# Re-scheduling the start-up phase (key/value projection, first weight splits, first routing rows) and the tail of the last FFN across the engines

A Trainium2 kernel in raw Bass, reviewed for correctness before it was run.

## The reference

~~~python
import numpy as np
import jax
import jax.numpy as jnp
def _softmax(x, axis=-1):
    return jax.nn.softmax(x, axis=axis)
def _gelu(x):
    return jax.nn.gelu(x, approximate=True)
def _silu(x):
    return jax.nn.silu(x)
def _sigmoid(x):
    return jax.nn.sigmoid(x)
def _layernorm(x, axis=-1, eps=1e-05):
    m = jnp.mean(x, axis=axis, keepdims=True)
    v = jnp.var(x, axis=axis, keepdims=True)
    return (x - m) / jnp.sqrt(v + eps)
def _scatter_add(tgt, idx, src, axis=0):
    return tgt.at[idx].add(src)
def _segment_sum(src, seg, n):
    return jax.ops.segment_sum(src, seg, n)
kernel_name = 'mk_xattn_ffn_d2_seqx_r8_1c0767'
def setup_inputs(seed: int=0):
    np.random.seed(seed)
    _w = jnp.asarray
    def _rec_inputs():
        import jax
        import jax.numpy as jnp
        _rk = jax.random.key(seed)
        x = -7.109e-05 + 0.9999 * jax.random.normal(jax.random.fold_in(_rk, 1), (4, 256, 256), jnp.float32)
        _lenS = 256 - jax.random.randint(jax.random.fold_in(_rk, 7), (4,), 0, max(1, 256 // 4) + 1, jnp.int32)
        _lenS2 = 256 - jax.random.randint(jax.random.fold_in(_rk, 8), (4,), 0, max(1, 256 // 4) + 1, jnp.int32)
        _ctx_512P = jax.random.normal(jax.random.fold_in(_rk, 11), (4, 16, 64), jnp.float32)
        _ctx_512c = jax.random.dirichlet(jax.random.fold_in(_rk, 511), 0.3 * jnp.ones((16,), jnp.float32), (4, 256))
        _ctx_512t = jnp.einsum('bsk,bkd->bsd', _ctx_512c, _ctx_512P)
        _ctx_512t = _ctx_512t * jax.lax.rsqrt(jnp.mean(jnp.square(_ctx_512t)) + 1e-12) * 0.953939
        ctx_512 = 2.81802e-05 + 1.00001 * (_ctx_512t + 0.3 * jax.random.normal(jax.random.fold_in(_rk, 611), (4, 256, 64), jnp.float32))
        _validS = jnp.arange(256)[None, :] < _lenS[:, None]
        _validS2 = jnp.arange(256)[None, :] < _lenS2[:, None]
        _causal = jnp.tril(jnp.ones((256, 256), dtype=bool))
        mask_SxS2_bk1 = jnp.broadcast_to(_validS2[0:1, :], (256, 256))
        mask_BxS2_bf0 = jnp.logical_not(jnp.ones((4, 256), dtype=bool))
        return (x, ctx_512, mask_SxS2_bk1, mask_BxS2_bf0)
    x, ctx_512, mask_SxS2_bk1, mask_BxS2_bf0 = _rec_inputs()
    def _L0_xattn_setup():
        import jax, jax.numpy as jnp
        import numpy as np
        EPS = 1e-06
        IMAGE_DIMS = 256
        key = jax.random.key(seed)
        k1, k2, k3 = jax.random.split(key, 3)
        B, I, J, D = (16, 256, 256, 64)
        p = jax.random.normal(k1, (B, I, J), dtype=jnp.float32)
        k_v = jax.random.normal(k2, (B, J, D), dtype=jnp.float32)
        W_k = jax.random.normal(k3, (D, D), dtype=jnp.float32) * (1.0 / np.sqrt(D))
        b_k = jnp.zeros((D,), dtype=jnp.float32)
        ln_gamma = jnp.ones((J,), dtype=jnp.float32)
        ln_beta = jnp.zeros((J,), dtype=jnp.float32)
        return {'p': p, 'k_v': k_v, 'W_k': W_k, 'b_k': b_k, 'ln_gamma': ln_gamma, 'ln_beta': ln_beta}
    _L0_xattn_all = _L0_xattn_setup()
    _L0_xattn_in = {k: v for k, v in _L0_xattn_all.items() if k in ('W_k', 'b_k', 'ln_gamma', 'ln_beta')}
    del _L0_xattn_all
    def _L0_ffn_setup():
        import jax, jax.numpy as jnp
        import numpy as np
        from jax import lax
        DIM = 256
        E = 8
        K = 2
        RANK = 32
        CAP_FACTOR = 1.25
        def gelu(x):
            return jax.nn.gelu(x, approximate=False)
        def _moe_forward(x, gate_w, w1, b1, w2, b2, wd, wu, sw1, sb1, sw2, sb2, swd, swu):
            B, S, D = x.shape
            T = B * S
            cap = max(1, int(T * CAP_FACTOR / E))
            xt = x.reshape(T, D)
            logits = xt @ gate_w
            probs_full = jax.nn.softmax(logits, axis=-1)
            top_p, top_i = lax.top_k(probs_full, K)
            out = jnp.zeros_like(xt)
            for k in range(K):
                e = top_i[:, k]
                w = top_p[:, k]
                onehot = jax.nn.one_hot(e, E, dtype=jnp.int32)
                pos_all = jnp.cumsum(onehot, axis=0) - 1
                pos = jnp.take_along_axis(pos_all, e[:, None], axis=1)[:, 0]
                keep = pos < cap
                pos_c = jnp.where(keep, pos, cap)
                buf = jnp.zeros((E, cap, D), x.dtype).at[e, pos_c].set(xt * keep[:, None].astype(x.dtype), mode='drop')
                h = gelu(jnp.einsum('ecd,edf->ecf', buf, w1) + b1[:, None, :])
                y = jnp.einsum('ecf,efd->ecd', h, w2) + b2[:, None, :]
                a = jnp.einsum('ecr,erd->ecd', gelu(jnp.einsum('ecd,edr->ecr', buf, wd)), wu)
                y = y + a
                tok = y[e, jnp.minimum(pos_c, cap - 1)]
                out = out + tok * keep[:, None].astype(x.dtype) * w[:, None]
            sh = gelu(xt @ sw1 + sb1) @ sw2 + sb2
            sh = sh + gelu(xt @ swd) @ swu
            out = out + 0.2 * sh
            return out.reshape(B, S, D)
        key = jax.random.key(seed)
        ks = jax.random.split(key, 16)
        s = 0.02
        d, h = (DIM, 4 * DIM)
        inp = {'x': jax.random.normal(ks[0], (4, 256, d), dtype=jnp.float32), 'gate_w': jax.random.normal(ks[1], (d, E), dtype=jnp.float32) * s, 'w1': jax.random.normal(ks[2], (E, d, h), dtype=jnp.float32) * s, 'b1': jnp.zeros((E, h), dtype=jnp.float32), 'w2': jax.random.normal(ks[3], (E, h, d), dtype=jnp.float32) * s, 'b2': jnp.zeros((E, d), dtype=jnp.float32), 'wd': jax.random.normal(ks[4], (E, d, RANK), dtype=jnp.float32) * s, 'wu': jax.random.normal(ks[5], (E, RANK, d), dtype=jnp.float32) * s, 'sw1': jax.random.normal(ks[6], (d, h), dtype=jnp.float32) * s, 'sb1': jnp.zeros((h,), dtype=jnp.float32), 'sw2': jax.random.normal(ks[7], (h, d), dtype=jnp.float32) * s, 'sb2': jnp.zeros((d,), dtype=jnp.float32), 'swd': jax.random.normal(ks[8], (d, RANK), dtype=jnp.float32) * s, 'swu': jax.random.normal(ks[9], (RANK, d), dtype=jnp.float32) * s}
        return inp
    _L0_ffn_all = _L0_ffn_setup()
    _L0_ffn_in = {k: v for k, v in _L0_ffn_all.items() if k in ('gate_w', 'w1', 'b1', 'w2', 'b2', 'wd', 'wu', 'sw1', 'sb1', 'sw2', 'sb2', 'swd', 'swu')}
    del _L0_ffn_all
    def _L1_xattn_setup():
        import jax, jax.numpy as jnp
        import numpy as np
        B, S, H = (8, 256, 64)
        key = jax.random.key(seed)
        kq, kk, kqc, kwq, kwk = jax.random.split(key, 5)
        q = jax.random.normal(kq, (B, S, H), dtype=jnp.float32)
        k = jax.random.normal(kk, (B, S, H), dtype=jnp.float32)
        qc_score = jax.random.uniform(kqc, (B, S, S), dtype=jnp.float32)
        attn_mask = jnp.triu(jnp.ones((S, S), dtype=bool), k=1)
        key_padding_mask = jnp.zeros((B, S), dtype=bool)
        scale = 1.0 / np.sqrt(H)
        Wq = jax.random.normal(kwq, (H, H), dtype=jnp.float32) * scale
        Wk = jax.random.normal(kwk, (H, H), dtype=jnp.float32) * scale
        bq = jnp.zeros((H,), dtype=jnp.float32)
        bk = jnp.zeros((H,), dtype=jnp.float32)
        return {'q': q, 'k': k, 'attn_mask': attn_mask, 'key_padding_mask': key_padding_mask, 'qc_score': qc_score, 'Wq': Wq, 'bq': bq, 'Wk': Wk, 'bk': bk}
    _L1_xattn_all = _L1_xattn_setup()
    _L1_xattn_in = {k: v for k, v in _L1_xattn_all.items() if k in ('Wq', 'bq', 'Wk', 'bk')}
    del _L1_xattn_all
    def _L1_ffn_setup():
        import jax, jax.numpy as jnp
        import numpy as np
        HIDDEN = 256
        INTER = 688
        LUT_SIZE = 16
        def _ghost_linear(x, idx, lut):
            w = lut[idx]
            return jnp.einsum('bsh,oh->bso', x, w)
        key = jax.random.key(seed)
        k_x, k_lut, k_g, k_u, k_d = jax.random.split(key, 5)
        x = jax.random.normal(k_x, (2, 512, HIDDEN), dtype=jnp.float32)
        lut = jax.random.normal(k_lut, (LUT_SIZE,), dtype=jnp.float32) * 0.02
        gate_idx = jax.random.randint(k_g, (INTER, HIDDEN), 0, LUT_SIZE, dtype=jnp.int32)
        up_idx = jax.random.randint(k_u, (INTER, HIDDEN), 0, LUT_SIZE, dtype=jnp.int32)
        down_idx = jax.random.randint(k_d, (HIDDEN, INTER), 0, LUT_SIZE, dtype=jnp.int32)
        return {'x': x, 'lut': lut, 'gate_idx': gate_idx, 'up_idx': up_idx, 'down_idx': down_idx}
    _L1_ffn_all = _L1_ffn_setup()
    _L1_ffn_in = {k: v for k, v in _L1_ffn_all.items() if k in ('lut', 'gate_idx', 'up_idx', 'down_idx')}
    del _L1_ffn_all
    return {'x': x, 'ctx_512': ctx_512, 'mask_SxS2_bk1': mask_SxS2_bk1, 'mask_BxS2_bf0': mask_BxS2_bf0, 'L0_xattn_W_k': _L0_xattn_in['W_k'], 'L0_xattn_b_k': _L0_xattn_in['b_k'], 'L0_xattn_ln_gamma': _L0_xattn_in['ln_gamma'], 'L0_xattn_ln_beta': _L0_xattn_in['ln_beta'], 'L0_ffn_gate_w': _L0_ffn_in['gate_w'], 'L0_ffn_w1': _L0_ffn_in['w1'], 'L0_ffn_b1': _L0_ffn_in['b1'], 'L0_ffn_w2': _L0_ffn_in['w2'], 'L0_ffn_b2': _L0_ffn_in['b2'], 'L0_ffn_wd': _L0_ffn_in['wd'], 'L0_ffn_wu': _L0_ffn_in['wu'], 'L0_ffn_sw1': _L0_ffn_in['sw1'], 'L0_ffn_sb1': _L0_ffn_in['sb1'], 'L0_ffn_sw2': _L0_ffn_in['sw2'], 'L0_ffn_sb2': _L0_ffn_in['sb2'], 'L0_ffn_swd': _L0_ffn_in['swd'], 'L0_ffn_swu': _L0_ffn_in['swu'], 'L1_xattn_Wq': _L1_xattn_in['Wq'], 'L1_xattn_bq': _L1_xattn_in['bq'], 'L1_xattn_Wk': _L1_xattn_in['Wk'], 'L1_xattn_bk': _L1_xattn_in['bk'], 'L1_ffn_lut': _L1_ffn_in['lut'], 'L1_ffn_gate_idx': _L1_ffn_in['gate_idx'], 'L1_ffn_up_idx': _L1_ffn_in['up_idx'], 'L1_ffn_down_idx': _L1_ffn_in['down_idx']}
def reference(x, ctx_512, mask_SxS2_bk1, mask_BxS2_bf0, L0_xattn_W_k, L0_xattn_b_k, L0_xattn_ln_gamma, L0_xattn_ln_beta, L0_ffn_gate_w, L0_ffn_w1, L0_ffn_b1, L0_ffn_w2, L0_ffn_b2, L0_ffn_wd, L0_ffn_wu, L0_ffn_sw1, L0_ffn_sb1, L0_ffn_sw2, L0_ffn_sb2, L0_ffn_swd, L0_ffn_swu, L1_xattn_Wq, L1_xattn_bq, L1_xattn_Wk, L1_xattn_bk, L1_ffn_lut, L1_ffn_gate_idx, L1_ffn_up_idx, L1_ffn_down_idx):
    import jax
    import jax.numpy as jnp
    def _L0_xattn_ref(p, k_v, W_k, b_k, ln_gamma, ln_beta):
        import jax, jax.numpy as jnp
        import numpy as np
        EPS = 1e-06
        IMAGE_DIMS = 256
        kv = k_v @ W_k.T + b_k
        out = jnp.einsum('bij,bjd->bid', p, kv)
        scale = IMAGE_DIMS ** (-0.5)
        sim = jnp.einsum('bid,bjd->bij', out, kv) * scale
        mu = jnp.mean(sim, axis=-1, keepdims=True)
        var = jnp.var(sim, axis=-1, keepdims=True)
        sim = (sim - mu) * jax.lax.rsqrt(var + EPS) * ln_gamma + ln_beta
        attn = jax.nn.softmax(sim, axis=-1)
        return attn
    def _L0_ffn_ref(x, gate_w, w1, b1, w2, b2, wd, wu, sw1, sb1, sw2, sb2, swd, swu):
        import jax, jax.numpy as jnp
        import numpy as np
        from jax import lax
        DIM = 256
        E = 8
        K = 2
        RANK = 32
        CAP_FACTOR = 1.25
        def gelu(x):
            return jax.nn.gelu(x, approximate=False)
        def _moe_forward(x, gate_w, w1, b1, w2, b2, wd, wu, sw1, sb1, sw2, sb2, swd, swu):
            B, S, D = x.shape
            T = B * S
            cap = max(1, int(T * CAP_FACTOR / E))
            xt = x.reshape(T, D)
            logits = xt @ gate_w
            probs_full = jax.nn.softmax(logits, axis=-1)
            top_p, top_i = lax.top_k(probs_full, K)
            out = jnp.zeros_like(xt)
            for k in range(K):
                e = top_i[:, k]
                w = top_p[:, k]
                onehot = jax.nn.one_hot(e, E, dtype=jnp.int32)
                pos_all = jnp.cumsum(onehot, axis=0) - 1
                pos = jnp.take_along_axis(pos_all, e[:, None], axis=1)[:, 0]
                keep = pos < cap
                pos_c = jnp.where(keep, pos, cap)
                buf = jnp.zeros((E, cap, D), x.dtype).at[e, pos_c].set(xt * keep[:, None].astype(x.dtype), mode='drop')
                h = gelu(jnp.einsum('ecd,edf->ecf', buf, w1) + b1[:, None, :])
                y = jnp.einsum('ecf,efd->ecd', h, w2) + b2[:, None, :]
                a = jnp.einsum('ecr,erd->ecd', gelu(jnp.einsum('ecd,edr->ecr', buf, wd)), wu)
                y = y + a
                tok = y[e, jnp.minimum(pos_c, cap - 1)]
                out = out + tok * keep[:, None].astype(x.dtype) * w[:, None]
            sh = gelu(xt @ sw1 + sb1) @ sw2 + sb2
            sh = sh + gelu(xt @ swd) @ swu
            out = out + 0.2 * sh
            return out.reshape(B, S, D)
        return _moe_forward(x, gate_w, w1, b1, w2, b2, wd, wu, sw1, sb1, sw2, sb2, swd, swu)
    def _L1_xattn_ref(q, k, attn_mask, key_padding_mask, qc_score, Wq, bq, Wk, bk):
        import jax, jax.numpy as jnp
        import numpy as np
        B, S, H = (8, 256, 64)
        qp = jnp.einsum('bsh,oh->bso', q, Wq) + bq
        kp = jnp.einsum('bth,oh->bto', k, Wk) + bk
        scaling = jnp.asarray(float(H) ** (-0.5), dtype=qp.dtype)
        scores = jnp.einsum('bsh,bth->bst', qp, kp) * scaling
        scores = scores * qc_score
        mask = attn_mask[None, :, :] | key_padding_mask[:, None, :]
        scores = jnp.where(mask, -jnp.inf, scores)
        return jax.nn.softmax(scores, axis=-1)
    def _L1_ffn_ref(x, lut, gate_idx, up_idx, down_idx):
        import jax, jax.numpy as jnp
        import numpy as np
        HIDDEN = 256
        INTER = 688
        LUT_SIZE = 16
        def _ghost_linear(x, idx, lut):
            w = lut[idx]
            return jnp.einsum('bsh,oh->bso', x, w)
        gate = _ghost_linear(x, gate_idx, lut)
        up = _ghost_linear(x, up_idx, lut)
        h = jax.nn.silu(gate) * up
        return _ghost_linear(h, down_idx, lut)
    x = x + _L0_xattn_ref(_layernorm(x, axis=-1), ctx_512, L0_xattn_W_k, L0_xattn_b_k, L0_xattn_ln_gamma, L0_xattn_ln_beta)
    x = x + _L0_ffn_ref(_layernorm(x, axis=-1), L0_ffn_gate_w, L0_ffn_w1, L0_ffn_b1, L0_ffn_w2, L0_ffn_b2, L0_ffn_wd, L0_ffn_wu, L0_ffn_sw1, L0_ffn_sb1, L0_ffn_sw2, L0_ffn_sb2, L0_ffn_swd, L0_ffn_swu)
    x = x + _L1_xattn_ref(ctx_512, ctx_512, mask_SxS2_bk1, mask_BxS2_bf0, _layernorm(x, axis=-1), L1_xattn_Wq, L1_xattn_bq, L1_xattn_Wk, L1_xattn_bk)
    x = x + _L1_ffn_ref(_layernorm(x, axis=-1), L1_ffn_lut, L1_ffn_gate_idx, L1_ffn_up_idx, L1_ffn_down_idx)
    return x
_drawn_inputs = setup_inputs
def setup_inputs(seed=0):
    import zlib
    import numpy as np
    out = dict(_drawn_inputs(seed))
    spreads = {'L0_xattn_b_k': (0.0, 2.0),
     'L0_xattn_ln_gamma': (1.0, 0.6),
     'L0_xattn_ln_beta': (0.0, 0.8),
     'L0_ffn_b1': (0.0, 0.8),
     'L0_ffn_b2': (0.0, 0.317),
     'L0_ffn_sb1': (0.0, 0.8),
     'L0_ffn_sb2': (0.0, 0.374),
     'L1_xattn_bq': (0.0, 2.0),
     'L1_xattn_bk': (0.0, 2.0)}
    factors = {'ctx_512': 2.878,
     'L0_xattn_W_k': 8.0,
     'L0_ffn_wd': 8.0,
     'L0_ffn_wu': 8.0,
     'L0_ffn_swd': 8.0,
     'L0_ffn_swu': 8.0,
     'L1_xattn_Wq': 2.961,
     'L1_xattn_Wk': 2.982}
    for name, (base, spread) in spreads.items():
        noise = np.random.default_rng([zlib.crc32(name.encode()), seed]).standard_normal(out[name].shape)
        drawn = base * np.exp(spread * noise) if base else spread * noise
        out[name] = jnp.asarray(drawn.astype(out[name].dtype))
    for name, factor in factors.items():
        out[name] = (out[name] * factor).astype(out[name].dtype)
    return out
~~~

## The kernel before

This version passed the check below.

Parts that the change does not touch are left out, as marked.

~~~python
from contextlib import ExitStack
import concourse.bass as bass
from concourse import mybir
F32 = mybir.dt.float32
F32R = mybir.dt.float32r
BF16 = mybir.dt.bfloat16
I32 = mybir.dt.int32
U32 = mybir.dt.uint32
U8 = mybir.dt.uint8
ALU = mybir.AluOpType
ACT = mybir.ActivationFunctionType
AX = mybir.AxisListType
P = 128
B, S, D = 4, 256, 256
NTOK = B * S
T = NTOK // P
HT = T // 2
DK = D // P
H = 64
E, TOPK, RANK = 8, 2, 32
HID = 1024
CAP = int(NTOK * 1.25 / E)
SLOTS = TOPK * CAP
NF = HID // P
STEPS = NF + 1
UNITS = E + 2
UTOK = NTOK // 2
WSTEP = 512
AHEAD = 6
LAG = 2
RING = 3
INTER, LUTN = 688, 16
NG = -(-INTER // P)
LASTG = INTER - (NG - 1) * P
GATE0, UP0, DOWN0 = 0, DK * INTER, 2 * DK * INTER
LUTW = DOWN0 + NG * D
JOB_W = (1216, 832, 832, 832, LUTW - 1216 - 3 * 832)
JOB_AT = tuple(sum(JOB_W[:n]) for n in range(5))
JOBS, JW = len(JOB_W), max(JOB_W)
LOOP_AT = JOB_AT[1] - JOB_W[1]
SHARE = 3
EARLY = 5
JOPS = 2 * LUTN + 2
BIG = 1.0e6
LOWEST = -3.4028235e38
CONSTS = 8 + E
ROW = D + TOPK
def program(nc, t):
    xbuf = t["xbuf"]
    ctx = ExitStack()
    with ctx:
        def sb(name, shape, dt=F32):
            return ctx.enter_context(nc.sbuf_tensor(name, shape, dt))
        def sem(name):
            return ctx.enter_context(nc.semaphore(name))
# ... lines 56 to 129 left out
        hb = [ctx.enter_context(nc.psum_tensor(f"hb{i}", [P, 512], F32)) for i in range(RING)]
        yb = [ctx.enter_context(nc.psum_tensor(f"yb{i}", [P, 512], F32)) for i in range(2)]
        tb = [ctx.enter_context(nc.psum_tensor(f"tb{i}", [P, 512], F32)) for i in range(2)]
        rb = ctx.enter_context(nc.psum_tensor("rb", [P, 512], F32))
# ... lines 134 to 235 left out
        def _(sp):
            for b in range(B):
                sp.dma_start(x[:, 2 * b:2 * b + 2, :],
                             t["x"][b].rearrange("(i p) d -> p i d", p=P)).then_inc(x_in[b], 16)
                if b == 0:
                    sp.dma_start(ctxT[:, :], t["ctxT"]).then_inc(ctx_in, 16)
                    sp.dma_start(projw[:, :, :], t["projw"]).then_inc(ctx_in, 16)
            sp.dma_start(gamma[:, :], t["gamma"]).then_inc(ln_in, 16)
            sp.dma_start(beta[:, :], t["beta"]).then_inc(ln_in, 16)
            sp.dma_start(gate_w[:, :, :], t["gate_w"].rearrange("(k p) e -> p k e", p=P)).then_inc(gate_in, 16)
            for q in range(3):
                sp.dma_start(raw[:, 3 * q:3 * q + 3, :], third(0, q)).then_inc(raw_in[q], 16)
# ... lines 248 to 258 left out
            def refill(u, src):
                for q in range(3):
                    sp.wait_ge(w_lo_ok, (u - 1) * STEPS + 3 * q + 3)
                    sp.dma_start(raw[:, 3 * q:3 * q + 3, :], third(src, q)).then_inc(raw_in[q], 16)
            def load_rows(u, turn, reused=True):
                rows = t["xbuf"][u - 1, :, :]
                sp.wait_ge(scattered, 16 * T * TOPK)
# ... lines 266 to 304 left out
        def _(gp):
            gp.memset(zeros[:, :], 0.0).then_inc(zero_ok, 1)
            gp.memset(ident[:, :], 0.0).then_inc(raw_consts, 1)
            gp.memset(before[:, :], 1.0).then_inc(raw_consts, 1)
            gp.memset(ones[:, :], 1.0).then_inc(consts_ok, 1)
            gp.memset(minus_half[:, :], -0.5).then_inc(consts_ok, 1)
            gp.memset(xg[:, :, 2, :], 0.0).then_inc(consts_ok, 1)
            gp.memset(round_of[:, 0, 0:1], 1.0).then_inc(raw_consts, 1)
            gp.memset(round_of[:, 0, 1:2], 0.0).then_inc(raw_consts, 1)
            gp.memset(round_of[:, 1:3, 0:1], 0.0).then_inc(raw_consts, 1)
            gp.memset(round_of[:, 1:3, 1:2], 1.0).then_inc(raw_consts, 1)
            for e in range(E):
                gp.memset(expert_no[:, e:e + 1], float(e)).then_inc(consts_ok, 1)
            gp.wait_ge(raw_consts, 6)
            gp.memset(round_of[0:CAP - P, 1, 0:1], 1.0).then_inc(consts_ok, 1)
            gp.memset(round_of[0:CAP - P, 1, 1:2], 0.0).then_inc(consts_ok, 1)
            gp.memset(gate_parts[:, :, :].bitcast(F32), 0.0).then_inc(consts_ok, 1)
            gp.affine_select(out=ident[:, :], in_=ident[:, :], compare_op=ALU.not_equal, fill=1.0,
                             base=0, pattern=[[-1, P]], channel_multiplier=1).then_inc(consts_ok, 1)
            gp.affine_select(out=before[:, :], in_=before[:, :], compare_op=ALU.is_gt, fill=0.0,
                             base=0, pattern=[[1, P]], channel_multiplier=-1).then_inc(consts_ok, 1)
            gp.wait_ge(consts_ok, CONSTS)
            gp.memset(lowrank[H:P, :].bitcast(F32), 0.0).then_inc(ones_row, 1)
            gp.wait_ge(ones_row, 1)
            gp.memset(lowrank[H:H + 1, :].bitcast(F32), 1.0).then_inc(ones_row, 1)
            gp.wait_ge(ones_row, 2)
            done = {"vare": 0}
            def inv_std(stage, b, eps):
                ts = slice(2 * b, 2 * b + 2)
                gp.wait_ge(mv_ok[stage], 2 * b + 2)
                gp.tensor_scalar(vare[:, stage, ts], mv[:, stage, ts, 1], eps, None, ALU.add).then_inc(vare_ok, 1)
                done["vare"] += 1
                gp.wait_ge(vare_ok, done["vare"])
                gp.tensor_tensor(rstd[:, stage, ts], vare[:, stage, ts], minus_half[:, :], ALU.pow)\
                    .then_inc(rstd_ok[stage], 1)
            def split_lo(j, slot):
                gp.wait_ge(w_hi_ok, j + 1)
                gp.tensor_tensor(w_lo[:, slot, :], raw[:, slot, :], w_hi[:, slot, :].bitcast(F32), ALU.subtract)\
                    .then_inc(w_lo_ok, 1)
            def gain(b):
                gp.wait_ge(sm_in, 2 * b + 2)
                both = exp_rows(0, b)
                gp.tensor_tensor(both, both, gamma[:, :].unsqueeze(1).broadcast_to([P, 2, S]), ALU.mult)\
                    .then_inc(gain_ok, 1)
            for b in range(B):
                inv_std(0, b, 1e-5)
            gp.wait_ge(ln_in, 32)
            for j in range(5):
                split_lo(j, j)
            inv_std(1, 0, S * 1e-6)
            gain(0)
            inv_std(1, 1, S * 1e-6)
            gain(1)
            inv_std(1, 2, S * 1e-6)
            gain(2)
            inv_std(1, 3, S * 1e-6)
            gain(3)
            inv_std(2, 0, 1e-5)
            inv_std(2, 1, 1e-5)
            split_lo(5, 5)
            inv_std(2, 2, 1e-5)
            inv_std(2, 3, 1e-5)
            for j in range(6, STEPS):
                split_lo(j, j)
            gp.wait_ge(xbuf_zero, 32)
            rows = t["xbuf"].rearrange("e s d -> (e s) d")
            def scatter(tile):
                for k in range(TOPK):
                    gp.indirect_dma_start(rows, bass.IndirectOffsetOnAxis(ap=put_i[:, tile, k:k + 1], axis=0),
                                          xn[:, tile, :], None, bounds_check=E * SLOTS - 1, oob_is_err=False)\
                        .then_inc(scattered, 16)
            for half in range(2):
                gp.wait_ge(put_ok, half + 1)
                gp.wait_ge(wtok_ok, half + 1)
                for tile in range(HT * half, HT * half + HT):
                    scatter(tile)
            gp.wait_ge(w_lo_ok, STEPS + SHARE)
            for j in range(STEPS + SHARE, STEPS + AHEAD):
                split_lo(j, j % STEPS)
            def unit(u):
                for s in range(STEPS):
                    split_lo(u * STEPS + s + AHEAD, (s + AHEAD) % STEPS)
            unit(1)
            with gp.Fori(2, E - 1, 2) as u:
# ... lines 389 to 391 left out
            for s in range(STEPS - AHEAD):
                split_lo((E + 1) * STEPS + s + AHEAD, s + AHEAD)
            gp.wait_ge(get_ok, 2)
            gp.wait_ge(shared_read, 2)
# ... lines 396 to 403 left out
            for tile, k in ((0, 0), (1, 0), (2, 0), (0, 1), (1, 1), (3, 0), (2, 1), (3, 1)):
                get(tile, k)
            inv_std(3, 0, 1e-5)
            for tile, k in ((4, 0), (5, 0), (6, 0)):
                get(tile, k)
            inv_std(3, 1, 1e-5)
            get(4, 1)
            inv_std(4, 0, 1e-5)
            for tile, k in ((5, 1), (7, 0), (6, 1), (7, 1)):
                get(tile, k)
            for n in range(B * NG):
                gp.wait_ge(prod_ok, n + 1)
                r = n % RING
                gp.tensor_tensor(h_lo[:, r, 0:S], h32[:, r, 0:S], h_hi[:, r, 0:S].bitcast(F32), ALU.subtract)\
                    .then_inc(g_lo_ok, 1)
                if n == 1:
                    inv_std(4, 1, 1e-5)
                elif n == 3:
                    inv_std(3, 2, 1e-5)
                elif n == 4:
                    inv_std(3, 3, 1e-5)
                elif n == 8:
                    inv_std(4, 2, 1e-5)
                elif n == 12:
                    inv_std(4, 3, 1e-5)
        @block.tensor
        def _(pe):
            pe.wait_ge(ctx_in, 32)
            for n in range(2):
                pe.matmul(hb[n][0:H, :], projw[:, 0, :], ctxT[:, n * 512:(n + 1) * 512], start=True, stop=True)\
                    .then_inc(proj_mm, 1)
            for j in range(T):
                mm = pe.matmul(rb[:, j * H:(j + 1) * H], ctxT[:, j * P:(j + 1) * P], projw[:, 0, :],
                               start=True, stop=True)
            mm.then_inc(proj_mm, 1)
            pe.wait_ge(consts_ok, CONSTS)
            def transpose_p(b):
                pe.wait_ge(p_ok, 2 * b + 2)
                if b >= 2:
                    pe.wait_ge(pT_sb, b - 1)
                for i in range(2):
                    for k in range(2):
                        mm = pe.transpose(tb[b % 2][:, k * S + i * P:k * S + (i + 1) * P],
                                          xn[:, 2 * b + i, k * P:(k + 1) * P], ident[:, :])
                mm.then_inc(pT_mm, 1)
            def mix(b):
                pe.wait_ge(pT_sb, b + 1)
                pe.wait_ge(proj_sb, 3)
                if b >= 2:
                    pe.wait_ge(outT_sb, b - 1)
                for k in range(2):
                    mm = pe.matmul(yb[b % 2][0:H, 0:S], kv[:, 2 * b + k, :], pT[:, b % 2, k, :],
                                   start=(k == 0), stop=(k == 1))
                mm.then_inc(outT_mm, 1)
                pe.wait_ge(outT_sb, b + 1)
                if b == RING:
                    pe.wait_ge(sm_in, 2)
                for i in range(2):
                    mm = pe.matmul(hb[b % RING][:, i * S:(i + 1) * S], outT[:, b % 2, i * P:(i + 1) * P],
                                   kvT[:, b * S:(b + 1) * S], start=True, stop=True)
                mm.then_inc(sim_mm, 1)
            transpose_p(0)
            transpose_p(1)
            mix(0)
            transpose_p(2)
            mix(1)
            transpose_p(3)
            mix(2)
            mix(3)
            pe.wait_ge(pT_sb, B)
            pe.wait_ge(outT_sb, B)
            for w, bank in ((1, tb), (2, yb)):
                for n in range(2):
                    pe.matmul(bank[n][0:H, :], projw[:, w, :], ctxT[:, n * 512:(n + 1) * 512],
                              start=True, stop=True).then_inc(qk_mm, 1)
            def score(b):
                pe.wait_ge(qk_sb, 4)
                if b == 3:
                    pe.wait_ge(sc_sb, 3)
                for i in range(2):
                    mm = pe.matmul(sc_banks[b][:, i * S:(i + 1) * S], qT[:, b // 2, b % 2, i * P:(i + 1) * P],
                                   kT[:, b * S:(b + 1) * S], start=True, stop=True)
                mm.then_inc(sc_mm, 1)
            score(0)
            score(1)
            def transpose_rows(rows, blocks, width):
                for k in range(DK):
                    for c in range(blocks):
                        n = min(P, width - c * P)
                        mm = pe.transpose(tb[k][:, c * P:c * P + n], rows(c)[0:n, k * P:(k + 1) * P],
                                          ident[0:n, 0:n])
                mm.then_inc(xT_mm, 1)
            def token_rows(half):
                pe.wait_ge(xn_ok, HT * half + HT)
                if half:
                    pe.wait_ge(xT_lo_ok, 1)
                transpose_rows(lambda c: xn[:, HT * half + c, :], HT, UTOK)
            def logits_of(half):
                pe.wait_ge(xT_lo_ok, half + 1)
                for n in range(2 * DK):
                    k, a = n % DK, (xT_hi, xT_lo)[n // DK]
                    mm = pe.matmul(lt_banks[half][:, :], gate_parts[:, k, :], a[:, half, k, :],
                                   start=(n == 0), stop=(n == 3))
                mm.then_inc(logitsT_mm, 1)
            def logits_rows(half):
                pe.wait_ge(logitsT_sb, half + 1)
                for j in range(HT):
                    at = (HT * half + j) * P
                    mm = pe.transpose(ct_banks[half][:, j * 2 * E:(j + 1) * 2 * E], logitsT[:, at:at + P],
                                      ident[0:2 * E, 0:2 * E])
                mm.then_inc(logits_mm, 1)
            def count(half):
                pe.wait_ge(onehot_ok, half + 1)
# ... lines 517 to 521 left out
                for j in range(last + 1):
                    to = max(j + 1 - t0, 0)
                    src = onehot[:, j, :, :].rearrange("p k e -> p (k e)").unsqueeze(1)
                    mm = pe.matmul(counts[half][:, to * w:], ones[:, :], src.broadcast_to([P, HT - to, w]),
                                   start=False, stop=(j == last), skip_group_check=True)
                mm.then_inc(counts_mm, 1)
            pe.wait_ge(gate_ok, 2)
            token_rows(0)
            logits_of(0)
            logits_rows(0)
            def first(g, u, s, shared, turn):
# ... lines 533 to 537 left out
                for i, (w, a, k) in enumerate(terms):
                    mm = pe.matmul(hb[s % RING][:, 0:n], w[:, s, k * P:(k + 1) * P], a[:, turn, k, 0:n],
                                   start=(i == 0), stop=(i == len(terms) - 1))
                mm.then_inc(mm1, 1)
            def second(g, s, shared):
                pe.wait_ge(h_lo_ok, g + 1)
                for c in range(blocks_of(shared)):
# ... lines 545 to 549 left out
                    for i, (h, w) in enumerate(terms):
                        mm = pe.matmul(yb[c // 2][:, (c % 2) * D:(c % 2 + 1) * D], h, w[:, s, 2 * P:WSTEP],
                                       start=(s == 0 and i == 0 and c % 2 == 0),
                                       stop=(s == STEPS - 1 and i == len(terms) - 1), skip_group_check=True)
                mm.then_inc(mm2, 1)
            def unit(u, turn, shared=False, after_shared=False, rows=None):
                pe.wait_ge(xT_lo_ok, u + 2 if not shared or u else 1)
                for s in range(STEPS):
                    g = u * STEPS + s
# ... lines 559 to 610 left out
            def transpose_x3(b):
# ... lines 612 to 616 left out
                for i in range(2):
                    for k in range(DK):
                        mm = pe.transpose(tb[b % 2][:, k * S + i * P:k * S + (i + 1) * P],
                                          xn[:, 2 * b + i, k * P:(k + 1) * P], ident[:, :])
                mm.then_inc(x3T_mm, 1)
            def gate_up(b, f):
                n = b * NG + f
                if n < RING:
                    pe.wait_ge(h_hi_ok, UNITS * STEPS)
                else:
                    pe.wait_ge(prod_ok, n - RING + 1)
                if f == 0:
                    pe.wait_ge(x3T_lo, b + 1)
                for part, first_col in enumerate((GATE0, UP0)):
                    terms = [(w, a, k) for k in range(DK)
                             for w, a in ((gw_hi, xT_hi), (gw_lo, xT_hi), (gw_hi, xT_lo))]
                    for i, (w, a, k) in enumerate(terms):
                        at = first_col + k * INTER + f * P
                        mm = pe.matmul(hb[n % RING][:, part * S:(part + 1) * S], w[:, at:at + P],
                                       a[:, b % 2, k, 0:S], start=(i == 0), stop=(i == len(terms) - 1))
                mm.then_inc(gu_mm, 1)
            def down(b, f):
                n = b * NG + f
                if n == NG:
                    pe.wait_ge(shared_read, 4)
                if f == 0 and b >= 2:
                    pe.wait_ge(x4_ok, b - 1)
                pe.wait_ge(g_lo_ok, n + 1)
                K = P if f < NG - 1 else LASTG
                for i in range(2):
                    for j, (h, w) in enumerate(((h_hi, gw_hi), (h_lo, gw_hi), (h_hi, gw_lo))):
                        at = DOWN0 + f * D
                        mm = pe.matmul(down_banks[b % 2][:, i * D:(i + 1) * D], h[0:K, n % RING, i * P:(i + 1) * P],
                                       w[0:K, at:at + D], start=(f == 0 and i == 0 and j == 0),
                                       stop=(f == NG - 1 and j == 2), skip_group_check=True)
                mm.then_inc(down_mm, 1)
            pe.wait_ge(lk, JOBS * JOPS)
            transpose_x3(0)
            for n in range(B * NG + LAG):
                if n < B * NG:
                    gate_up(n // NG, n % NG)
                if n >= LAG:
                    down((n - LAG) // NG, (n - LAG) % NG)
                if n % NG == 4 and n // NG + 1 < B:
                    transpose_x3(n // NG + 1)
        @block.scalar
        def _(act):
            def copy(dst, src, scale=1.0):
                return act.activation(dst, src, ACT.Copy, scale=scale)
            act.wait_ge(proj_mm, 3)
            for n in range(2):
                copy(kvT[:, n * 512:(n + 1) * 512], hb[n][0:H, :]).then_inc(proj_sb, 1)
            copy(kv, rb[:, :].rearrange("p (t h) -> p t h", h=H)).then_inc(proj_sb, 1)
            act.wait_ge(gate_in, 16)
            act.wait_ge(consts_ok, CONSTS)
            copy(gate_parts[:, :, 0:E], gate_w[:, :, :]).then_inc(gate_ok, 1)
            def pT_copy(b):
                act.wait_ge(pT_mm, b + 1)
                if b >= 2:
                    act.wait_ge(outT_mm, b - 1)
                copy(pT[:, b % 2, :, :], tb[b % 2][:, :].rearrange("p (k s) -> p k s", k=2)).then_inc(pT_sb, 1)
            def outT_copy(b):
                act.wait_ge(outT_mm, b + 1)
                if b >= 2:
                    act.wait_ge(sim_mm, b - 1)
                copy(outT[:, b % 2, :], yb[b % 2][0:H, 0:S]).then_inc(outT_sb, 1)
            def exps(which, b):
                for i in range(2):
                    tile = 2 * b + i
                    act.wait_ge(nmx_ok, 2 * (which * B + b) + i + 1)
                    row = exp_rows(which, b)[:, i, :]
                    act.activation(row, row, ACT.Exp, bias=nmx[:, which, tile:tile + 1],
                                   scale=rstd[:, 3, tile:tile + 1] if which else 1.0, accum_out=esum[:, which, tile:tile + 1]).then_inc(exp_ok, 1)
            def split_hi(j, slot, u):
                act.wait_ge(raw_in[slot // 3], u * 16 + 16)
                if not isinstance(j, int) or j >= STEPS:
                    act.wait_ge(mm2, j - STEPS + 1)
                copy(w_hi[:, slot, :], raw[:, slot, :]).then_inc(w_hi_ok, 1)
            def standard_sim(b):
                act.wait_ge(nmr_ok, b + 1)
                for i in range(2):
                    tile = 2 * b + i
                    act.activation(exp_rows(0, b)[:, i, :], hb[b % RING][:, i * S:(i + 1) * S], ACT.Identity,
                                   bias=nmr[:, tile:tile + 1], scale=rstd[:, 1, tile:tile + 1]).then_inc(sm_in, 1)
            for j in range(3):
                split_hi(j, j, 0)
            pT_copy(0)
            pT_copy(1)
            for j in range(3, 5):
                split_hi(j, j, 0)
            outT_copy(0)
            pT_copy(2)
            outT_copy(1)
            standard_sim(0)
            pT_copy(3)
            outT_copy(2)
            standard_sim(1)
            exps(0, 0)
            outT_copy(3)
            standard_sim(2)
            exps(0, 1)
            for n in range(4):
                act.wait_ge(qk_mm, n + 1)
                if n < 2:
                    copy(qT[:, n, :, :], tb[n][0:H, :].rearrange("p (k s) -> p k s", k=2)).then_inc(qk_sb, 1)
                else:
                    copy(kT[:, (n - 2) * 512:(n - 1) * 512], yb[n - 2][0:H, :]).then_inc(qk_sb, 1)
            standard_sim(3)
            exps(0, 2)
            split_hi(5, 5, 0)
            def score_copy(b):
                act.wait_ge(sc_mm, b + 1)
                copy(scores[:, 2 * b:2 * b + 2, :], sc_banks[b][:, :].rearrange("p (i s) -> p i s", i=2),
                     scale=float(H) ** -0.5).then_inc(sc_sb, 1)
            def rows_hi(count, turn, width):
                act.wait_ge(xT_mm, count)
                for k in range(DK):
                    copy(xT_hi[:, turn, k, 0:width], tb[k][:, 0:width]).then_inc(xT_hi_ok, 1)
            def logits_copy(half):
                act.wait_ge(logitsT_mm, half + 1)
                copy(logitsT[:, half * UTOK:(half + 1) * UTOK], lt_banks[half][0:2 * E, :]).then_inc(logitsT_sb, 1)
            def logits_exp(half):
                ts = slice(HT * half, HT * half + HT)
                act.wait_ge(ldiff_ok, half + 1)
                act.activation(lexp[:, ts, :], ldiff[:, ts, :], ACT.Exp).then_inc(lexp_ok, 1)
            score_copy(0)
            score_copy(1)
            exps(0, 3)
            rows_hi(1, 0, UTOK)
            logits_copy(0)
            for j in range(6, STEPS):
                split_hi(j, j, 0)
            logits_exp(0)
            rows_hi(2, 1, UTOK)
            act.wait_ge(bias_in, 16)
            def gelu(g, s, n, expert):
# ... lines 753 to 756 left out
                if s < NF:
                    bias = b1[:, expert, s:s + 1]
                    act.activation(h32[:, s % RING, 0:n], hb[s % RING][:, 0:n], ACT.Gelu, bias=bias).then_inc(h32_ok, 1)
                    act.activation(h_hi[:, s % RING, 0:n], hb[s % RING][:, 0:n], ACT.Gelu, bias=bias)\
                        .then_inc(h_hi_ok, 1)
                else:
                    act.activation(h32[0:H, s % RING, 0:n], hb[s % RING][0:H, 0:n], ACT.Gelu).then_inc(h32_ok, 1)
                    act.activation(lowrank[0:H, 0:n], hb[s % RING][0:H, 0:n], ACT.Gelu).then_inc(h_hi_ok, 1)
            def read_y(u, g, turn):
                act.wait_ge(mm2, g)
# ... lines 767 to 769 left out
                for c in range(3):
                    if c == 2 and (not isinstance(u, int) or u > 1):
                        act.wait_ge(y_out[1], u * 16 - 16)
                    n = min(P, SLOTS - c * P)
# ... lines 774 to 803 left out
            def x3T_copy(b):
                act.wait_ge(x3T_mm, b + 1)
                if b >= 2:
                    act.wait_ge(gu_mm, (b - 1) * NG)
                copy(xT_hi[:, b % 2, :, 0:S], tb[b % 2][:, :].rearrange("p (k s) -> p k s", k=DK)).then_inc(x3T_hi, 1)
            x3T_copy(0)
            exps(1, 1)
            for n in range(B * NG):
# ... lines 812 to 815 left out
                act.wait_ge(gu_mm, n + 1)
                act.activation(h32[:, n % RING, S:2 * S], hb[n % RING][:, 0:S], ACT.Silu).then_inc(silu_ok, 1)
                if f == 4 and b + 1 < B:
                    x3T_copy(b + 1)
        @block.vector
        def _(dve):
# ... lines 822 to 858 left out
            for b in range(B):
                dve.wait_ge(rstd_ok[0], b + 1)
                for tile in (2 * b, 2 * b + 1):
                    normalise(0, tile, xn[:, tile, 0:D], x[:, tile, :], p_ok)
            dve.wait_ge(gate_ok, 1)
            dve.tensor_tensor(gate_parts[:, :, E:2 * E], gate_w[:, :, :], gate_parts[:, :, 0:E].bitcast(F32),
                              ALU.subtract).then_inc(gate_ok, 1)
            dve.wait_ge(ln_in, 32)
            def sim_stats(b):
# ... lines 868 to 875 left out
            def sim_rows(b):
                dve.wait_ge(gain_ok, b + 1)
                for i in range(2):
# ... lines 879 to 881 left out
                    dve.tensor_scalar(nmx[:, 0, col], mx[:, 0, col], -1.0, 0.0, ALU.mult, ALU.add).then_inc(nmx_ok, 1)
            def add_probs(which, b, stage, rows=(0, 1)):
                ts = slice(2 * b, 2 * b + 2)
                dve.wait_ge(exp_ok, 2 * (which * B + b) + 2)
                if rows[0] == 0:
# ... lines 887 to 893 left out
            def norm_x(stage, b, done):
                dve.wait_ge(rstd_ok[stage], b + 1)
                for tile in (2 * b, 2 * b + 1):
                    normalise(stage, tile, xn[:, tile, 0:D], x[:, tile, :], done)
            def rows_lo(count, turn, width):
                for k in range(DK):
                    dve.wait_ge(xT_hi_ok, (count - 1) * DK + k + 1)
# ... lines 901 to 903 left out
            def first_job(n):
                lookup(n, 0, 16, slice(0, JOB_W[0]), JOB_W[0])
            for n in range(EARLY - 1):
                first_job(n)
            sim_stats(0)
            offsets(0)
            first_job(EARLY - 1)
            sim_stats(1)
            offsets(1)
            sim_rows(0)
            sim_stats(2)
            offsets(2)
            sim_rows(1)
            sim_stats(3)
            add_probs(0, 0, 2)
            offsets(3)
            sim_rows(2)
            add_probs(0, 1, 2)
            sim_rows(3)
            norm_x(2, 0, xn_ok)
            norm_x(2, 1, xn_ok)
            add_probs(0, 2, 2)
            add_probs(0, 3, 2)
            rows_lo(1, 0, UTOK)
            norm_x(2, 2, xn_ok)
            norm_x(2, 3, xn_ok)
            n_rt = {"n": 0}
            def rts(ins):
                ins.then_inc(rt, 1)
                n_rt["n"] += 1
            def rt_wait():
                dve.wait_ge(rt, n_rt["n"])
            def choose(half):
                ts = slice(HT * half, HT * half + HT)
                dve.wait_ge(logits_mm, half + 1)
                dve.wait_ge(consts_ok, CONSTS)
                rts(dve.tensor_copy(logits[:, ts, :], parts[half][:, :, 0, :]))
                rt_wait()
                rts(dve.tensor_tensor(logits[:, ts, :], logits[:, ts, :], parts[half][:, :, 1, :], ALU.add))
                rt_wait()
                for tile in range(HT * half, HT * half + HT):
                    rts(dve.max(top8[:, tile, :], logits[:, tile, :]))
                rt_wait()
                for tile in range(HT * half, HT * half + HT):
                    rts(dve.max_index(topi[:, tile, :], top8[:, tile, :], logits[:, tile, :]))
# ... lines 949 to 962 left out
            def route(half):
                ts = slice(HT * half, HT * half + HT)
                dve.wait_ge(lexp_ok, half + 1)
                rts(dve.tensor_reduce(lrs[:, ts], lexp[:, ts, 0:E], AX.X, ALU.add))
# ... lines 967 to 1008 left out
            def weights_of(u, turn):
                if not isinstance(u, int) or u > 1:
                    dve.wait_ge(y_read, u * 3 - 6)
                    dve.wait_ge(wsel_ok, u - 1)
                dve.wait_ge(xg_in[turn], u * 16 + 16 if turn else u * 16)
                dve.tensor_tensor(wrow[:, :, :], xg[:, turn, :, D:ROW], round_of[:, :, :], ALU.mult).then_inc(wr_ok, 1)
                dve.wait_ge(wr_ok, u)
# ... lines 1016 to 1029 left out
            def add_shared(half):
                dve.wait_ge(mm2, STEPS if half == 0 else UNITS * STEPS)
                for i in range(2):
                    ts = slice(4 * half + 2 * i, 4 * half + 2 * i + 2)
# ... lines 1034 to 1090 left out
            with dve.Fori(2, E - 1, 2) as u:
# ... lines 1092 to 1095 left out
                unit(u + 1, 1, width=SLOTS, extra=pair(STEPS))
            unit(E, 0, width=UTOK, extra=unit8_extra)
            dve.wait_ge(shared_read, 2)
            unit(E + 1, 1, shared=True, extra=tail)
            norm_x(4, 0, x3n_ok)
            attend(1)
# ... lines 1102 to 1105 left out
            def finish(b):
                dve.wait_ge(down_mm, (b + 1) * NG)
                ts = slice(2 * b, 2 * b + 2)
                dve.tensor_tensor(x[:, ts, :], x[:, ts, :], down_banks[b % 2][:, :].rearrange("p (c d) -> p c d", c=2),
                                  ALU.add).then_inc(x4_ok, 1)
            x3T_split(0)
            for n in range(B * NG):
# ... lines 1113 to 1115 left out
                if n >= RING:
                    dve.wait_ge(down_mm, n - RING + 1)
                dve.tensor_tensor(h_hi[:, r, 0:S], h32[:, r, S:2 * S], hb[r][:, S:2 * S], ALU.mult)
                dve.tensor_tensor(h32[:, r, 0:S], h32[:, r, S:2 * S], hb[r][:, S:2 * S], ALU.mult).then_inc(prod_ok, 1)
                if n == 0:
                    add_probs(1, 1, 4, (0,))
                elif n == 1:
                    add_probs(1, 1, 4, (1,))
                elif n == 2:
                    for tile in range(4, T):
                        dve.wait_ge(gath_in[tile], 16 * TOPK)
                    add_shared(1)
                    norm_x(4, 1, x3n_ok)
                elif n == 3:
                    dve.wait_ge(shared_read, 4)
                    combined(2)
                elif n == 4:
                    combined(3)
                elif n == 5:
                    attend(2)
                elif n == 6:
                    attend(3)
                elif n == 8:
                    add_probs(1, 2, 4)
                elif n == 9:
                    norm_x(4, 2, x3n_ok)
                elif n == 11:
                    add_probs(1, 3, 4, (0,))
                elif n == 12:
                    add_probs(1, 3, 4, (1,))
                elif n == 15:
                    norm_x(4, 3, x3n_ok)
                if f == 4 and b + 1 < B:
                    x3T_split(b + 1)
                if f == 2 and b > 0:
                    finish(b - 1)
            finish(B - 1)
def kernel(**inputs):
    import numpy as np
    import concourse.bacc as bacc
    from concourse.bass_utils import run_bass_kernel_spmd
    def arr(name):
        return np.ascontiguousarray(inputs[name])
    def lanes(a, n=P):
        return np.ascontiguousarray(np.broadcast_to(a, (n, *a.shape)))
    def stream(w1, w2, wd, wu, b2):
        first = w1.reshape(DK, P, NF, P).transpose(1, 2, 0, 3).reshape(P, NF, DK * P)
        second = w2.reshape(NF, P, D).transpose(1, 0, 2)
        low = np.concatenate([wd] * (P // RANK), axis=1).reshape(DK, P, P).transpose(1, 0, 2).reshape(P, 1, DK * P)
        up = np.concatenate([wu, wu, b2[None, :], np.zeros((P - 2 * RANK - 1, D), w1.dtype)])[:, None, :]
        main = np.concatenate([first, second], axis=2)
        return np.concatenate([main, np.concatenate([low, up], axis=2)], axis=1).reshape(P, STEPS * WSTEP)
    ffn = {n: arr("L0_ffn_" + n) for n in
           ("w1", "b1", "w2", "b2", "wd", "wu", "sw1", "sb1", "sw2", "sb2", "swd", "swu", "gate_w")}
    wpack = np.stack([stream(ffn["sw1"], ffn["sw2"], ffn["swd"], ffn["swu"], ffn["sb2"])]
                     + [stream(*(ffn[n][e] for n in ("w1", "w2", "wd", "wu", "b2"))) for e in range(E)])
    b1 = np.concatenate([ffn["sb1"][None, :], ffn["b1"]]).reshape(E + 1, NF, P).transpose(2, 0, 1)
    one = np.ones((1, NTOK), np.float32)
    ctxT = np.concatenate([arr("ctx_512").reshape(NTOK, H).T, one])
    projw = np.stack([np.concatenate([arr(w).T, arr(b)[None, :]]) for w, b in
                      (("L0_xattn_W_k", "L0_xattn_b_k"), ("L1_xattn_Wq", "L1_xattn_bq"), ("L1_xattn_Wk", "L1_xattn_bk"))],
                     axis=1)
# ... lines 1178 to 1181 left out
    arrays = {
        "x": arr("x"), "ctxT": ctxT, "projw": projw,
        "gamma": lanes(arr("L0_xattn_ln_gamma")), "beta": lanes(arr("L0_xattn_ln_beta")),
        "gate_w": ffn["gate_w"], "b1": b1, "wpack": wpack,
        "idx": idx, "lut": lanes(arr("L1_ffn_lut")),
        "mask": arr("mask_SxS2_bk1"), "pad": lanes(arr("mask_BxS2_bf0")),
# ... lines 1188 to 1190 left out
    tensors = {n[:-5]: nc.dram_tensor(n, a.shape, mybir.dt.from_np(a.dtype), kind="ExternalInput").ap()
               for n, a in arrays.items()}
    tensors["xbuf"] = nc.dram_tensor("xbuf_dram", (E, SLOTS, ROW), F32).ap()
    tensors["ybuf"] = nc.dram_tensor("ybuf_dram", (E * SLOTS + 1, D), F32).ap()
    tensors["out"] = nc.dram_tensor("out_dram", (B, S, D), F32, kind="ExternalOutput").ap()
# ... lines 1196 to 1198 left out
~~~

## The change

The value projection is split. Tiles 0 and 1 go to `hb[2]` behind the first transpose, and tiles 2 to 7 go to `rb` behind the second, so that the first attention product no longer waits for the copy of all eight tiles. Most of the first unit's hi/lo weight splits on ScalarE and GpSimd move behind the attention work that is on the critical path. On VectorE, `rows_lo(1, 0, UTOK)` goes ahead of the last probability add. In the final FFN loop, probability adds, statistics and `finish` are spread over later iterations.

~~~diff
--- before.py
+++ after.py
@@ -348,9 +348,9 @@
                     .then_inc(gain_ok, 1)
             for b in range(B):
                 inv_std(0, b, 1e-5)
             gp.wait_ge(ln_in, 32)
-            for j in range(5):
+            for j in range(2):
                 split_lo(j, j)
             inv_std(1, 0, S * 1e-6)
             gain(0)
             inv_std(1, 1, S * 1e-6)
@@ -360,9 +360,10 @@
             inv_std(1, 3, S * 1e-6)
             gain(3)
             inv_std(2, 0, 1e-5)
             inv_std(2, 1, 1e-5)
-            split_lo(5, 5)
+            for j in range(2, STEPS - 3):
+                split_lo(j, j)
             inv_std(2, 2, 1e-5)
             inv_std(2, 3, 1e-5)
             for j in range(6, STEPS):
                 split_lo(j, j)
@@ -421,22 +422,18 @@
                 elif n == 3:
                     inv_std(3, 2, 1e-5)
                 elif n == 4:
                     inv_std(3, 3, 1e-5)
-                elif n == 8:
+                elif n == 9:
                     inv_std(4, 2, 1e-5)
-                elif n == 12:
+                elif n == 13:
                     inv_std(4, 3, 1e-5)
         @block.tensor
         def _(pe):
             pe.wait_ge(ctx_in, 32)
             for n in range(2):
                 pe.matmul(hb[n][0:H, :], projw[:, 0, :], ctxT[:, n * 512:(n + 1) * 512], start=True, stop=True)\
                     .then_inc(proj_mm, 1)
-            for j in range(T):
-                mm = pe.matmul(rb[:, j * H:(j + 1) * H], ctxT[:, j * P:(j + 1) * P], projw[:, 0, :],
-                               start=True, stop=True)
-            mm.then_inc(proj_mm, 1)
             pe.wait_ge(consts_ok, CONSTS)
             def transpose_p(b):
                 pe.wait_ge(p_ok, 2 * b + 2)
                 if b >= 2:
@@ -447,9 +444,9 @@
                                           xn[:, 2 * b + i, k * P:(k + 1) * P], ident[:, :])
                 mm.then_inc(pT_mm, 1)
             def mix(b):
                 pe.wait_ge(pT_sb, b + 1)
-                pe.wait_ge(proj_sb, 3)
+                pe.wait_ge(proj_sb, 3 if b == 0 else 4)
                 if b >= 2:
                     pe.wait_ge(outT_sb, b - 1)
                 for k in range(2):
                     mm = pe.matmul(yb[b % 2][0:H, 0:S], kv[:, 2 * b + k, :], pT[:, b % 2, k, :],
@@ -461,10 +458,17 @@
                 for i in range(2):
                     mm = pe.matmul(hb[b % RING][:, i * S:(i + 1) * S], outT[:, b % 2, i * P:(i + 1) * P],
                                    kvT[:, b * S:(b + 1) * S], start=True, stop=True)
                 mm.then_inc(sim_mm, 1)
+            def values(tiles, bank):
+                for j in tiles:
+                    mm = pe.matmul(bank[:, j * H:(j + 1) * H], ctxT[:, j * P:(j + 1) * P], projw[:, 0, :],
+                                   start=True, stop=True)
+                mm.then_inc(proj_mm, 1)
             transpose_p(0)
+            values(range(2), hb[2])
             transpose_p(1)
+            values(range(2, T), rb)
             mix(0)
             transpose_p(2)
             mix(1)
             transpose_p(3)
@@ -662,15 +666,8 @@
         @block.scalar
         def _(act):
             def copy(dst, src, scale=1.0):
                 return act.activation(dst, src, ACT.Copy, scale=scale)
-            act.wait_ge(proj_mm, 3)
-            for n in range(2):
-                copy(kvT[:, n * 512:(n + 1) * 512], hb[n][0:H, :]).then_inc(proj_sb, 1)
-            copy(kv, rb[:, :].rearrange("p (t h) -> p t h", h=H)).then_inc(proj_sb, 1)
-            act.wait_ge(gate_in, 16)
-            act.wait_ge(consts_ok, CONSTS)
-            copy(gate_parts[:, :, 0:E], gate_w[:, :, :]).then_inc(gate_ok, 1)
             def pT_copy(b):
                 act.wait_ge(pT_mm, b + 1)
                 if b >= 2:
                     act.wait_ge(outT_mm, b - 1)
@@ -697,16 +694,26 @@
                 for i in range(2):
                     tile = 2 * b + i
                     act.activation(exp_rows(0, b)[:, i, :], hb[b % RING][:, i * S:(i + 1) * S], ACT.Identity,
                                    bias=nmr[:, tile:tile + 1], scale=rstd[:, 1, tile:tile + 1]).then_inc(sm_in, 1)
-            for j in range(3):
-                split_hi(j, j, 0)
+            for n in range(2):
+                act.wait_ge(proj_mm, n + 1)
+                copy(kvT[:, n * 512:(n + 1) * 512], hb[n][0:H, :]).then_inc(proj_sb, 1)
+            act.wait_ge(gate_in, 16)
+            act.wait_ge(consts_ok, CONSTS)
+            copy(gate_parts[:, :, 0:E], gate_w[:, :, :]).then_inc(gate_ok, 1)
             pT_copy(0)
+            def values_copy(n, tiles, bank):
+                act.wait_ge(proj_mm, n)
+                copy(kv[:, tiles, :], bank[:, :].rearrange("p (t h) -> p t h", h=H)[:, tiles, :]).then_inc(proj_sb, 1)
+            values_copy(3, slice(0, 2), hb[2])
             pT_copy(1)
-            for j in range(3, 5):
-                split_hi(j, j, 0)
+            values_copy(4, slice(2, T), rb)
+            split_hi(0, 0, 0)
+            split_hi(1, 1, 0)
             outT_copy(0)
             pT_copy(2)
+            split_hi(2, 2, 0)
             outT_copy(1)
             standard_sim(0)
             pT_copy(3)
             outT_copy(2)
@@ -722,9 +729,10 @@
                 else:
                     copy(kT[:, (n - 2) * 512:(n - 1) * 512], yb[n - 2][0:H, :]).then_inc(qk_sb, 1)
             standard_sim(3)
             exps(0, 2)
-            split_hi(5, 5, 0)
+            for j in range(3, STEPS - 3):
+                split_hi(j, j, 0)
             def score_copy(b):
                 act.wait_ge(sc_mm, b + 1)
                 copy(scores[:, 2 * b:2 * b + 2, :], sc_banks[b][:, :].rearrange("p (i s) -> p i s", i=2),
                      scale=float(H) ** -0.5).then_inc(sc_sb, 1)
@@ -922,10 +930,10 @@
             sim_rows(3)
             norm_x(2, 0, xn_ok)
             norm_x(2, 1, xn_ok)
             add_probs(0, 2, 2)
+            rows_lo(1, 0, UTOK)
             add_probs(0, 3, 2)
-            rows_lo(1, 0, UTOK)
             norm_x(2, 2, xn_ok)
             norm_x(2, 3, xn_ok)
             n_rt = {"n": 0}
             def rts(ins):
@@ -1135,20 +1143,21 @@
                     attend(2)
                 elif n == 6:
                     attend(3)
                 elif n == 8:
-                    add_probs(1, 2, 4)
+                    add_probs(1, 2, 4, (0,))
                 elif n == 9:
+                    add_probs(1, 2, 4, (1,))
                     norm_x(4, 2, x3n_ok)
-                elif n == 11:
+                elif n == 12:
                     add_probs(1, 3, 4, (0,))
-                elif n == 12:
+                elif n == 13:
                     add_probs(1, 3, 4, (1,))
                 elif n == 15:
                     norm_x(4, 3, x3n_ok)
                 if f == 4 and b + 1 < B:
                     x3T_split(b + 1)
-                if f == 2 and b > 0:
+                if f == 3 and b > 0:
                     finish(b - 1)
             finish(B - 1)
 def kernel(**inputs):
     import numpy as np
~~~

## The check

The check is the build for the chip, then a run in the instruction-level simulator with its race detector on. The run must end, and the outputs must be finite and agree with the reference within bounds. The ways it can end:

A. it passes
B. a data race: two accesses to the same memory (SBUF, PSUM or DRAM) that nothing orders, a PSUM bank conflict among them
C. a semaphore race: a wait that different increments can meet, or an increment or clear that is not ordered with a wait and can change what the wait sees
D. deadlock or hang: instructions wait on each other for ever, whether the build finds the cycle, the simulator stops, or the run times out
E. NaN or inf turns up in an output or on the way
F. wrong values: finite, but they differ from the reference by more than the check allows
G. a read of memory that was never written or still holds another tile's data, or an access out of bounds
H. the build refuses the kernel: no space, an operand or instruction that the hardware rules do not allow, or a check of the builder such as low-precision accumulation
I. the chip stops the program with an error

## The review, before the run

**Value projection, `proj_mm` and `proj_sb`.** PE alone raises `proj_mm`: 1 and 2 for `hb[0]` and `hb[1]`, 3 after `values(range(2), hb[2])`, 4 after `values(range(2, T), rb)`. ScalarE waits for 1, 2, 3 and 4 in that order. It alone raises `proj_sb`: two `kvT` copies, then `values_copy(3, ...)`, then `values_copy(4, ...)`. `mix(0)` reads `kvT` and `kv` tiles 0 and 1, and its wait for 3 covers exactly those. Later mixes wait for 4 and read tiles 2 to 7. Each semaphore has one writer engine, so no wait can be met by a different increment.

**PSUM banks.** `hb[2]` is next written by the similarity product of `mix(2)`. `mix(1)` has by then waited for `proj_sb` 4, and the `hb[2]` copy was increment 3. `rb` was read by increment 4, so any later PE write to it is also ordered. `hb[0]` and `hb[1]` are rewritten only after both `kvT` copies. ScalarE now reads `hb[0]` while PE may write `hb[1]`, but each [P, 512] F32 tensor is its own bank. The Trainium skill's PSUM page forbids two engines in one bank and quadrant at once; no such pair appears.

**Columns.** Tiles 0 and 1 fill columns 0–127 of `hb[2]`. Tiles 2 to 7 fill columns 128–511 of `rb`. The copies slice the same `tiles`, so nothing unwritten is read. Each matmul is its own start/stop group, so clearing written-bits harms no accumulation.

**Start-up cycles.** GpSimd holds `inv_std(1, 0)` until `w_hi_ok` is 2. ScalarE reaches `split_hi(1, 1, 0)` after `values_copy(4)`, which needs `p_ok` 4 and hence only stage-0 statistics, all issued earlier on GpSimd. The second block `range(2, STEPS - 3)` is 2..5 and needs `w_hi_ok` 6. ScalarE gives that after `exps(0, 2)`, which needs `gain(2)`, and after `standard_sim(3)`, which needs `inv_std(1, 3)`. GpSimd has issued both. All nine splits occur once, in order, on both engines.

**Refill.** It waits for `w_lo_ok` 3, 6 and 9 in one loop. The third wait already depended on the unmoved 6..8 block, so the later 3 only delays it. VectorE's shared splits still follow `inv_std(2, 3)`, and they come after all nine GpSimd increments as before.

**`rows_lo` ahead of `add_probs(0, 3, 2)`.** It needs `xT_hi_ok`, so it needs `token_rows(0)` (`xn_ok` 4) and ScalarE past `exps(0, 3)`. `norm_x(2, 1)` and `sim_rows(3)` precede it on VectorE, so there is no cycle. `inv_std(2, 2)` needs only `add_probs(0, 2, 2)`.

**Tail loop.** VectorE raises `mv_ok[4]` to 6 at n=9, and GpSimd waits for it at its n=9, after `prod_ok` 10. `norm_x(4, 2)` then gets `rstd_ok[4]` 3. VectorE stalls there, but GpSimd needs nothing later from it. The n=13 pair works the same way, and `norm_x(4, 3)` at n=15 precedes PE's `transpose_x3(3)` at 16. The reciprocal half of a split `add_probs` runs with row 0, as `(1, 1)` already did.

**`finish` at f=3.** It runs at n=9, 15 and 21. `down` index 12, at PE trip 14, needs `x4_ok` 1 from n=9. Index 18, at trip 20, needs `x4_ok` 2 from n=15. VectorE at n=15 needs `down_mm` 13, which is trip 14. No loop closes. The two `down_banks` alternate, so the read and the next write stay apart.

**Numerics.** Operands, accumulation orders and dtypes are unchanged.

**Least trust.** The left-out allocations. `kv` is used without an index in the old copy, so it may be a view, and `xT_lo` could share bytes with exponent rows. The weight splits only stay or move later, and `kv` is still consumed by `mix(3)` before later stages. One access moved earlier that could expose sharing is `rows_lo`, before `add_probs(0, 3, 2)`.

Chances: A 87, B 5, C 2, D 3, E 0.5, F 1, G 0.5, H 1, I 0.

Forecast: A

## The result

The version passed the check.

## Which parts matter

Each of these was run through the same check:

- the change without its part at lines 425 to 438 (from `elif n == 8:`) of the kernel before: failed with a data race ("PsumBankConflict: PSUM bank conflict (core 0): Activation READ(hb2) and the earlier PE WRITE(hb2) both use PSUM bank 2, partitions 0-31, and nothing orders them: the earlier instruction is PE instruction #16 and engine Activation is only synchronized with PE instructions through #14. Two engines may not access one 2048-byte PSUM bank within the same 32-partition quadrant at the same time, reads included and whether or not their bytes overlap (here partitions 0-127 on PE and 0-127 on Activation): the bank is one single-ported RAM per partition and the har")
- the change without its part at lines 451 to 467 (from `pe.wait_ge(proj_sb, 3)`) of the kernel before: deadlocked ("DeadlockException: Deadlock detected! / simulate(): machine quiescent with 51 timeline(s) still parked — deadlock: /   core 0 I-2463: parked on SemWait { wait: SyncWait { sync_type: semaphore, id: 146, ant_name: Some("proj_mm"), wait_mode: sem_ge_imm, wait_value: Some(3), wait_reg: None }, receive_overhead_ns: 8 }")
- the change without its part at lines 666 to 709 (from `act.wait_ge(proj_mm, 3)`) of the kernel before: failed with a data race ("PsumBankConflict: PSUM bank conflict (core 0): Activation READ(rb) and the earlier PE WRITE(rb) both use PSUM bank 7, partitions 0-31, and nothing orders them: the earlier instruction is PE instruction #13 and engine Activation is only synchronized with PE instructions through #8. Two engines may not access one 2048-byte PSUM bank within the same 32-partition quadrant at the same time, reads included and whether or not their bytes overlap (here partitions 0-127 on PE and 0-127 on Activation): the bank is one single-ported RAM per partition and the hardwa")

## Why

**The value projection handoff.** PE alone raises `proj_mm`, and ScalarE alone raises `proj_sb`. After the change `proj_mm` reads 1 and 2 after the `hb[0]` and `hb[1]` matmuls, 3 after `values(range(2), hb[2])` and 4 after `values(range(2, T), rb)`. ScalarE waits for `n + 1` at each `kvT` copy, then for 3 and 4 in `values_copy`. Each number means one bank is finished. `mix(0)` reads `kv` tiles 0 and 1 behind `proj_sb` 3, and later mixes wait for 4.

**Three parts, one numbering.** The runs with a part left out decide this place. With the old eight-matmul batch kept on PE, that batch was increment 3. `values_copy(3, ...)` could then start before the new `hb[2]` matmuls, and the run failed on "Activation READ(hb2) and the earlier PE WRITE(hb2)". Counting PE matmuls and transposes from one gives two for `kvT`, eight for the batch, four transposes up to #14, then the two `hb[2]` matmuls at #15 and #16. The message has #16 against "through #14", which is the increment `pT_copy(0)` waited for.

With the old ScalarE part kept, `act.wait_ge(proj_mm, 3)` guarded a read of all of `rb`, while 3 now meant `hb[2]`. The order is then two matmuls, four transposes, the `hb[2]` pair at #7 and #8, four transposes, and the first `rb` matmul at #13. The message has #13 against "through #8".

With PE's new `values` left out, nothing raised `proj_mm` above 2. PE's code comes to `mix(0)` after the first two transposes, and ScalarE's comes to `values_copy(3, ...)` after `pT_copy(0)`. The run ended with a wait for `proj_mm` 3 parked. No instruction was left that could meet it.

**Reuse of the banks.** `hb[2]` is next written in `mix(2)`, after `mix(1)` waited for `proj_sb` 4, and the copy out of `hb[2]` was increment 3. The matmuls fill columns 0–127 of `hb[2]` and 128–511 of `rb`. `values_copy` takes the same `tiles` from each, so no unwritten column is read.

**The moved weight splits.** GpSimd now does two splits before `inv_std(1, 0, ...)`, and ScalarE gives `w_hi_ok` 2 before any similarity work. ScalarE's fourth split comes after `exps(0, 2)`. That needs `nmx_ok`, which VectorE gives after `dve.wait_ge(gain_ok, b + 1)`, and GpSimd raises `gain_ok` in `gain`, later in its own code. Had GpSimd kept `range(5)` there, it would have waited for `w_hi_ok` 4 ahead of `gain(0)`, which closes a cycle. This was not run.

**The tail.** VectorE raises `prod_ok` 10 at n=9, then does `add_probs(1, 2, 4, (1,))` and waits in `norm_x(4, 2, x3n_ok)`. GpSimd reaches `inv_std(4, 2, 1e-5)` at its n=9, after `prod_ok` 10, so it can answer. At n=10 it would need `prod_ok` 11, which VectorE raises only after that wait, and both would stop. This was not run.

NG is 6, so inside the loop `finish` runs at n=9, 15 and 21. PE needs `x4_ok` 1 at trip 14 and 2 at trip 20, and VectorE gives them at n=9 and n=15.

**What is not settled.** The errors reported by the three failing runs all concern the projection handoff. The first left-out part also held the `inv_std` trip numbers, but its reported error names `hb2`, so it says nothing about the tail. The left-out ScalarE part also held the early weight splits, but its reported error names `rb`, so it says nothing about them. The split order, `rows_lo` and the tail moves were not run on their own; for them there is only the pass of the whole and the reading above. Several bodies, such as `sim_stats` and the waits in `transpose_x3`, are left out.

## On a chip

The pass gives no chip timing, so whether the re-ordering shortens the kernel is open; nothing shown measures it. By the Trainium skill's page "ScalarE: Activation LUTs", functions such as exp are table approximations generated to per-function error budgets, so accuracy on a chip also remains to be compared with the reference.

## The review in hindsight

The review forecast A, and that was right. The step that the extra runs bear on is the count in its first paragraph: `proj_mm` 1, 2, 3 and 4 matched to four banks, with ScalarE waiting for them "in that order". The three runs with a part left out fail where that matching is broken: twice as a bank conflict and once as a wait nobody meets.

Its start-up trace also holds. It placed GpSimd's two early splits before `inv_std(1, 0)` and showed that ScalarE's later splits need from GpSimd only work it has already issued. The tail was worked with trip numbers that agree with NG = 6.

One point stayed open. Under "Least trust" it named possible sharing in the left-out allocations, which could not be checked from the text. The three runs with a part left out do not test that; they show that PE and ScalarE must change together in the numbering it had already verified.

## What to carry to other kernels

When a batch of producer work is split or moved so that the number or order of its increments changes, renumber its counting semaphore on both sides. For every wait value, name the instruction that is that increment and the bank it finishes: here one stale side gave a bank conflict, and a missing producer gave a deadlock. PSUM waits must cover the whole bank and quadrant, because two engines may not touch it at once even at different columns.
